# A change to a kernel

A Trainium2 kernel in raw Bass. Each change is traced through the code before it is run; then its result is given, and at the end why.

## The inputs

From the reference program:

~~~python
kernel_name = 'mk_recurrent_d1_jaxref_r4_0cc78c'
_drawn_inputs = setup_inputs
def setup_inputs(seed: int=0):
    np.random.seed(seed)
    _w = jnp.asarray
    def _L0_attn_setup():
        import jax, jax.numpy as jnp
        import numpy as np
        B, S, D = (2, 512, 1024)
        NH, NKV = (32, 8)
        HD = D // NH
        NREP = NH // NKV
        SCALE = HD ** (-0.5)
        key = jax.random.key(seed)
        kx, kq, kk, kv, ko = jax.random.split(key, 5)
        s = 0.02
        return {'x': jax.random.normal(kx, (B, S, D), dtype=jnp.float32), 'wq': jax.random.normal(kq, (D, NH * HD), dtype=jnp.float32) * s, 'wk': jax.random.normal(kk, (D, NKV * HD), dtype=jnp.float32) * s, 'wv': jax.random.normal(kv, (D, NKV * HD), dtype=jnp.float32) * s, 'wo': jax.random.normal(ko, (NH * HD, D), dtype=jnp.float32) * s}
    _L0_attn_in = _L0_attn_setup()
    def _L0_ffn_setup():
        import jax, jax.numpy as jnp
        import numpy as np
        B, S, D, O, E, R = (2, 1024, 1024, 1024, 8, 16)
        TOP_K = 2
        SCALING = 32.0 / 16.0
        key = jax.random.key(seed)
        k = jax.random.split(key, 6)
        x = jax.random.normal(k[0], (B, S, D), dtype=jnp.float32)
        W_base = jax.random.normal(k[1], (O, D), dtype=jnp.float32) * 0.02
        b_base = jax.random.normal(k[2], (O,), dtype=jnp.float32) * 0.02
        W_router = jax.random.normal(k[3], (E, D), dtype=jnp.float32) * 0.01
        lora_A = jax.random.normal(k[4], (E, R, D), dtype=jnp.float32) * (1.0 / np.sqrt(D))
        lora_B = jax.random.normal(k[5], (E, O, R), dtype=jnp.float32) * 0.02
        return {'x': x, 'W_base': W_base, 'b_base': b_base, 'W_router': W_router, 'lora_A': lora_A, 'lora_B': lora_B}
    _L0_ffn_in = _L0_ffn_setup()
    _d = {'L0_attn_x': _L0_attn_in['x'], 'L0_attn_wq': _L0_attn_in['wq'], 'L0_attn_wk': _L0_attn_in['wk'], 'L0_attn_wv': _L0_attn_in['wv'], 'L0_attn_wo': _L0_attn_in['wo'], 'L0_ffn_W_base': _L0_ffn_in['W_base'], 'L0_ffn_b_base': _L0_ffn_in['b_base'], 'L0_ffn_W_router': _L0_ffn_in['W_router'], 'L0_ffn_lora_A': _L0_ffn_in['lora_A'], 'L0_ffn_lora_B': _L0_ffn_in['lora_B']}
    _x0 = _d['L0_attn_x']
    _d['L0_attn_x'] = jax.random.normal(jax.random.fold_in(jax.random.key(seed), 1), (2, 2048, 1024), dtype=_x0.dtype)
    del _x0
    return _d
def setup_inputs(seed=0):
    import zlib
    import numpy as np
    out = dict(_drawn_inputs(seed))
    spreads = {}
    factors = {'L0_attn_wq': 8.0,
     'L0_attn_wk': 8.0,
     'L0_attn_wv': 3.862,
     'L0_attn_wo': 3.914,
     'L0_ffn_W_base': 4.694,
     'L0_ffn_b_base': 25.433,
     'L0_ffn_W_router': 8.0,
     'L0_ffn_lora_A': 8.0,
     'L0_ffn_lora_B': 8.0}
    for name, (base, spread) in spreads.items():
        noise = np.random.default_rng([zlib.crc32(name.encode()), seed]).standard_normal(out[name].shape)
        drawn = base * np.exp(spread * noise) if base else spread * noise
        out[name] = jnp.asarray(drawn.astype(out[name].dtype))
    for name, factor in factors.items():
        out[name] = (out[name] * factor).astype(out[name].dtype)
    return out
~~~

## The kernel

This version passes the check below. Parts that the changes do not touch are left out, as marked.

~~~python
from contextlib import ExitStack
import concourse.bass as bass
from concourse import mybir
FP32 = mybir.dt.float32
FP32R = mybir.dt.float32r
BF16 = mybir.dt.bfloat16
ALU = mybir.AluOpType
ACT = mybir.ActivationFunctionType
AX = mybir.AxisListType
P = 128
B, S, D = 2, 2048, 1024
T = B * S
KT = D // P
NH, NKV, HD = 32, 8, 32
NREP = NH // NKV
SCALE = float(HD) ** -0.5
E, R = 8, 16
EPS = 1e-5
LORA_SCALING = 2.0
MASKED = -1.0e38
CH = 512
TPC = CH // P
NCH = T // CH
CPB = S // CH
NG = B * NKV
NT = T // P
C_V, C_R, C_Q, C_K, C_A = 0, NKV * HD, NKV * HD + E, NKV * HD + E + NH * HD, NKV * HD + E + NH * HD + NKV * HD
WCOLS = C_A + E * R
C_SPLIT = C_Q + 4 * P
class Step:
    def __init__(self, pair, u):
        self.pair, self.u = pair, u
    def lin(self, per_step, offset=0):
        return self.pair * (2 * per_step) + (self.u * per_step + offset)
def wait_apart(engine, semaphore, value, passed):
    engine.wait_ge(semaphore, value)
    engine.sem_inc(passed, 1)
def bcast(ap, axis, count):
    ap = ap.unsqueeze(axis)
    shape = list(ap.shape)
    shape[axis] = count
    return ap.to_broadcast(shape)
def project(nc, x, wall, sc, ident):
    ctx = ExitStack()
    with ctx:
        def sb(name, shape, dt=FP32):
            return ctx.enter_context(nc.sbuf_tensor(name, shape, dt))
        def sem(name):
            return ctx.enter_context(nc.semaphore(name))
        w_hi = sb("w_hi", [P, KT, WCOLS], FP32R)
        w_lo = sb("w_lo", [P, KT, WCOLS], FP32R)
        WPART = max(C_SPLIT, WCOLS - C_SPLIT)
        with nc.sbuf_tensor("w_raw", [P, 8, WPART], FP32) as w_raw:
# ... lines 54 to 73 left out
        acc = [ctx.enter_context(nc.psum_tensor(f"acc{i}", [P, 512], FP32)) for i in range(4)]
        turned = [ctx.enter_context(nc.psum_tensor(f"turned{i}", [P, 512], FP32)) for i in range(4)]
# ... lines 76 to 99 left out
        NA = 16
        NTR = 2 * TPC
        NQ = NH * HD // P
        NK = NKV * HD // P
        NO = NQ + NK + 1
        NLN, NRT = 7, 17
        def w_piece(i):
            half, k = i // KT, i % KT
            c0, c1 = ((0, C_SPLIT), (C_SPLIT, WCOLS))[half]
            slot = i % 8
            return k, slice(c0, c1), slot, w_raw[:, slot, 0:c1 - c0]
        def load_w(engine, i):
            k, cols, slot, raw = w_piece(i)
            engine.dma_start(raw, wall[k * P:(k + 1) * P, cols]).then_inc(w_loaded[slot], 16)
        block = ctx.enter_context(nc.Block())
        def over_chunks(engine, pair_of_chunks):
            with engine.Fori(0, 2) as pair:
                pair_of_chunks(pair, 0, False)
            pair_of_chunks(2, 1, False)
            pair_of_chunks(3, 1, True)
        @block.sync
        def _(sp):
            def load_x(t, m):
                row = m * CH + t * P
                sp.dma_start(x_sb[:, t, :], x[bass.ds(row, P), :] if not isinstance(row, int) else x[row:row + P, :]) \
                  .then_inc(x_loaded[t], 16)
            def store_xt(m, u):
                wait_apart(sp, turn_free, m.lin(NTR, NTR + 4), passed)
                for dst, src in ((sc["xt_hi"], xt_hi[u]), (sc["xt_lo"], xt_lo[u])):
                    for t in range(TPC):
                        sp.dma_start(dst[:, bass.ds(m.lin(TPC, t), 1), :, :].squeeze(1),
                                     src[:, :, t * P:(t + 1) * P].bitcast(FP32)).then_inc(xt_stored[u], 16)
# ... lines 132 to 180 left out
        def _(pool):
            for e in range(E):
                last = nc.gpsimd.memset(rank[:, :, e:e + 1], float(E - e))
            last.then_inc(rank_ready, 1)
        @block.scalar
        def _(act):
            def turn_high(m, u, j):
                t, half = j // 2, j % 2
                act.wait_ge(turn_full, m.lin(NTR, j + 1))
                if j == 0:
                    act.wait_ge(xt_stored[u], m.pair * (16 * 2 * TPC) + 16 * 2 * TPC)
                nc.scalar.activation(xt_hi[u][:, half * 4:half * 4 + 4, t * P:(t + 1) * P],
                                     turned[j % 4][:, :].rearrange("p (k c) -> p k c", k=4), ACT.Copy) \
                    .then_inc(turn_hi, 1)
            def deviation(m):
                act.wait_ge(var_ready, m.lin(1, 1))
                nc.scalar.activation(std[:, :], var[:, :], ACT.Sqrt).then_inc(std_ready, 1)
# ... lines 198 to 241 left out
        def _(dve):
            def linker(sem_, start):
                done = [0]
                def link(ins):
                    done[0] += 1
                    ins.then_inc(sem_, 1)
                    dve.wait_ge(sem_, start(done[0]))
                return link, done
# ... lines 250 to 273 left out
            def turn_low(m, u, j):
                t, half = j // 2, j % 2
                dve.wait_ge(turn_hi, m.lin(NTR, j + 1))
                at = (slice(None), slice(half * 4, half * 4 + 4), slice(t * P, (t + 1) * P))
                nc.vector.tensor_sub(xt_lo[u][at], turned[j % 4][:, :].rearrange("p (k c) -> p k c", k=4),
                                     xt_hi[u][at].bitcast(FP32)).then_inc(turn_free, 1)
# ... lines 280 to 291 left out
            def winner(link, values, best, mask):
                link(nc.vector.tensor_reduce(best, values[:, :, :], AX.X, ALU.max))
                link(nc.vector.tensor_tensor(eq[:, :, :], values[:, :, :], bcast(best, 2, E), ALU.is_equal))
                link(nc.vector.tensor_mul(eq[:, :, :], eq[:, :, :], rank[:, :, :]))
                link(nc.vector.tensor_reduce(top[:, 4, :], eq[:, :, :], AX.X, ALU.max))
                link(nc.vector.tensor_tensor(mask[:, :, :], eq[:, :, :], bcast(top[:, 4, :], 2, E), ALU.is_equal))
            def pair_of_chunks(pair, b, last):
# ... lines 299 to 315 left out
                    nc.vector.tensor_sub(top[:, 2, :], top[:, 1, :], top[:, 0, :]).then_inc(gap_ready, 1)
                    for j in range(NQ + NK):
                        item, use = TPC + j, NO * u + j
                        dve.wait_ge(acc_hi, n.lin(NA, item + 1))
                        nc.vector.scalar_tensor_tensor(out_lo[use % 2][:, :], acc[item % 4][:, :],
                                                       SCALE if j < NQ else 1.0, out_hi[use % 2][:, :].bitcast(FP32),
                                                       ALU.mult, ALU.subtract).then_inc(acc_free, 1)
                        if j < NQ and ahead:
                            turn_low(m, 1 - u, j)
                        if j == 3:
                            dve.wait_ge(ratio_ready, n.lin(1, 1))
                            link(nc.vector.tensor_scalar(top[:, 5, :], top[:, 3, :], 1.0, None, ALU.add))
                            link(nc.vector.reciprocal(top[:, 6, :], top[:, 5, :]))
                            link(nc.vector.tensor_scalar(top[:, 6, :], top[:, 6, :], LORA_SCALING, None, ALU.mult))
                            link(nc.vector.tensor_mul(top[:, 7, :], top[:, 6, :], top[:, 3, :]))
                            link(nc.vector.tensor_mul(first[:, :, :], first[:, :, :], bcast(top[:, 6, :], 2, E)))
                            link(nc.vector.tensor_mul(second[:, :, :], second[:, :, :], bcast(top[:, 7, :], 2, E)))
                            nc.vector.tensor_add(hw[:, :].rearrange("p (t e r) -> p t e r", t=TPC, e=E),
                                                 bcast(first[:, :, :], 3, R), bcast(second[:, :, :], 3, R)) \
                                .then_inc(route_ready, 1)
                            assert done[0] == NRT, done
                    dve.wait_ge(acc_hi, n.lin(NA, NA - 1))
                    nc.vector.tensor_mul(hw[:, :], acc[(NA - 2) % 4][:, :], hw[:, :]).then_inc(acc_free, 2)
                    dve.wait_ge(acc_hi, n.lin(NA, NA))
                    use = NO * u + NO - 1
                    nc.vector.tensor_sub(out_lo[use % 2][:, :], hw[:, :], out_hi[use % 2][:, :].bitcast(FP32)) \
                        .then_inc(hw_lo_ready, 1)
            over_chunks(dve, pair_of_chunks)
        @block.tensor
        def _(pe):
            def turn(m, j):
                t, half = j // 2, j % 2
                pe.wait_ge(xn_ready, m.lin(TPC, t + 1))
                pe.wait_ge(turn_free, m.lin(NTR, j + 1))
                for i in range(4):
                    k = half * 4 + i
                    ins = nc.tensor.transpose(turned[j % 4][:, i * P:(i + 1) * P], x_sb[:, t, k * P:(k + 1) * P], ident[:, :])
                ins.then_inc(turn_full, 1)
            def product(out, lhs, rhs):
                for k in range(KT):
                    (lh, ll), (rh, rl) = lhs(k), rhs(k)
                    nc.tensor.matmul(out, lh, rh, start=(k == 0), stop=False)
                    nc.tensor.matmul(out, lh, rl, start=False, stop=False)
                    ins = nc.tensor.matmul(out, ll, rh, start=False, stop=(k == KT - 1))
                return ins
            zero = Step(0, 0)
            for j in range(NTR):
                turn(zero, j)
            pe.wait_ge(w_lo_ready, KT)
            def pair_of_chunks(pair, b, last):
                for u in range(2):
                    n = Step(pair, u)
                    m = Step(pair, 1) if u == 0 else Step(pair + 1, 0)
                    ahead = not (last and u == 1)
                    def weights(k, c0, c1):
                        return w_hi[:, k, c0:c1], w_lo[:, k, c0:c1]
                    def tokens(k, c0=0, c1=CH):
                        return xt_hi[u][:, k, c0:c1], xt_lo[u][:, k, c0:c1]
                    pe.wait_ge(turn_free, n.lin(NTR, NTR + 4))
                    for t in range(TPC):
                        pe.wait_ge(acc_free, n.lin(NA, t + 1))
                        product(acc[t % 4][:, C_V:C_Q], lambda k: tokens(k, t * P, (t + 1) * P),
                                lambda k: weights(k, C_V, C_Q)).then_inc(acc_full, 1)
                    for j in range(NQ + NK + 1):
                        item = TPC + j
                        c0 = C_Q + j * P
                        if c0 == C_SPLIT:
                            pe.wait_ge(w_lo_ready, 2 * KT)
                        pe.wait_ge(acc_free, n.lin(NA, item + 1))
                        product(acc[item % 4][:, :], lambda k: weights(k, c0, c0 + P), tokens).then_inc(acc_full, 1)
                        if j < NQ and ahead:
                            turn(m, j)
                    pe.wait_ge(route_ready, n.lin(1, 1))
                    pe.wait_ge(acc_free, n.lin(NA, NA))
                    for t in range(TPC):
                        ins = nc.tensor.matmul(acc[(NA - 1) % 4][:, t * P:(t + 1) * P], hw[:, t * P:(t + 1) * P],
                                               ident[:, :], start=True, stop=True)
                    ins.then_inc(acc_full, 1)
            over_chunks(pe, pair_of_chunks)
def pieces_of(c):
    return [(i, h, p) for i in range(TPC) for h in range(NREP) for p in range(c + 1)]
def keys_of(c, i, p):
    return min(CH, (TPC * c + i + 1) * P - CH * p)
def tiles_of(c):
    return [(j, i) for j in range(TPC * (c + 1)) for i in range(max(0, j - TPC * c), TPC)]
TURN_AFTER = 3
NROWS, NCOLS, NPROBS = 4, 3, 11
ROWS = []
for _c in range(CPB):
    for _n, _piece in enumerate(pieces_of(_c)):
        ROWS.append(("S", _c, _n == len(pieces_of(_c)) - 1, _piece))
        if _n == TURN_AFTER - 1:
            ROWS.append(("M", (_c - 1) % CPB))
NSG = len(ROWS)
TILES = [(c, j, i) for c in range(CPB) for j, i in tiles_of(c)]
NTG = len(TILES)
T_OFF = [sum(len(tiles_of(cc)) for cc in range(c)) for c in range(CPB + 1)]
J_OFF = [TPC * c * (c + 1) // 2 for c in range(CPB + 1)]
NJG = J_OFF[CPB]
PER_VISIT = 2
NVG = NJG // PER_VISIT
LEAD = 84
VISIT_AFTER = 3
def tiles_through(c, j):
    return T_OFF[c] + sum(1 for t in tiles_of(c) if t[0] <= j)
def cols_slot(u):
    return u % NCOLS
def before_in(slot_of, count, t):
    return next(p for p in range(t - 1, -count, -1) if slot_of(p % count) == slot_of(t))
def rows_slot(k):
    return k % NROWS
def rows_due(t):
    return LEAD + t * NSG // NTG
ADDS = [[0, 1, 2, 3], [0, 3, 5, 6, 7], [0, 3, 5, 6, 8, 9, 10, 11], [0, 3, 5, 6, 8, 10, 12, 13, 14, 15]]
DMA_ADDS = [[], [1, 2, 4], [1, 2, 4, 7], [1, 2, 4, 7, 9, 11]]
RING = [(c, j) for c in range(CPB) for j in range(TPC * (c + 1)) if j not in ADDS[c][:1] + DMA_ADDS[c][:1]]
NRG = len(RING)
def probs_slot(g):
    return g % NPROBS
def visit_of(c, j):
    return (J_OFF[c] + j) // PER_VISIT
EVENTS = {}
def event(t, kind, c, *details):
    EVENTS.setdefault(t % NTG, []).append((kind, c, t // NTG, *details))
def weighed_at(c, j):
    return tiles_through(c, j - j % PER_VISIT + PER_VISIT - 1) + VISIT_AFTER - 1
for _c in range(CPB):
    for _j in range(0, TPC * (_c + 1), PER_VISIT):
        event(weighed_at(_c, _j), "W", _c, _j)
    event(weighed_at(_c, _j) + 2, "O", _c)
    for _list, _kind in ((ADDS, "A"), (DMA_ADDS, "D")):
        for _j in _list[_c][1:]:
            event(max(tiles_through(_c, _j) - 1, weighed_at(_c, _list[_c][0])), _kind, _c, _j)
for _c in range(CPB):
    _t = weighed_at((_c + 1) % CPB, 0) + (0 if _c + 1 < CPB else NTG)
    event(_t, "Y", _c)
    event(_t + 4, "L1", _c)
    event(_t + 11, "I", _c)
    event(_t + 12, "L2", _c)
    event(_t + 15, "L3", _c)
    event(_t + 19, "N", _c)
    event(_t + 20, "L4", _c)
event(VISIT_AFTER + 2, "K", 0)
COLS = []
for _t in range(NTG):
    COLS.append(("T", _t))
    COLS += [("Y", e[1]) for e in EVENTS.get(_t, []) if e[0] == "Y"]
NUG = len(COLS)
AT_T = [COLS.index(("T", t)) for t in range(NTG)]
AT_Y = [COLS.index(("Y", c)) for c in range(CPB)]
def stage(c):
    order = []
    for t in range(T_OFF[c], T_OFF[c + 1]):
        order.append(("T", t, *TILES[t][1:]))
        for k in range(rows_due(t), rows_due(t + 1)):
            row = ROWS[k % NSG]
            own = k // NSG - (1 if row == ("M", CPB - 1) else 0)
            order.append((row[0], k // NSG, k % NSG, own, *row[1:]))
        for kind, cc, back, *details in EVENTS.get(t, []):
            order.append((kind, cc, back, *details))
    return order
STAGES = [stage(c) for c in range(CPB)]
def of_group_before(op):
    return op[0] not in "TSM" and op[2] == 1
def of_group_after(op):
    return op[0] in "SM" and op[3] == 1
FIRST_ROWS = [k for k in range(LEAD) if ROWS[k] != ("M", CPB - 1)]
NADD = sum(len(a) - 1 for a in ADDS if a)
NDMA = sum(len(a) - 1 for a in DMA_ADDS if a)
def adds_through(c, j):
    return sum(max(0, len(a) - 1) for a in ADDS[:c]) + sum(1 for t in ADDS[c][1:] if t <= j)
def dma_adds_through(c, j):
    return sum(max(0, len(a) - 1) for a in DMA_ADDS[:c]) + sum(1 for t in DMA_ADDS[c][1:] if t <= j)
def attend(nc, sc, ident, ident_r, mask_ji, tri, wb, lb):
    ctx = ExitStack()
    with ctx:
        def sb(name, shape, dt=FP32):
            return ctx.enter_context(nc.sbuf_tensor(name, shape, dt))
        def sem(name):
            return ctx.enter_context(nc.semaphore(name))
        K1 = 3 * HD
        NL = NREP * CH // P
        with nc.sbuf_tensor("gw_raw", [P, KT + 1, D], FP32) as gw_raw:
            pass
        q_st = [sb(f"q_st{i}", [K1 + 1, NREP, CH], FP32R) for i in range(CPB - 1)]
        k_st = [sb("k_st0", [K1 + 1, S], FP32R)]
        sb("gw_raw_end", [P, D])
        q_st.append(sb("q_st_last", [K1 + 1, NREP, CH], FP32R))
        k_st.append(sb("k_st1", [K1 + 1, S], FP32R))
        v_st = [sb(f"v_st{i}", [P, S // P, HD]) for i in range(2)]
        ones = sb("ones", [P, HD])
        probs = [sb(f"probs{i}", [P, NREP, CH]) for i in range(NPROBS)]
        added = [sb(f"added{i}", [P, NREP, CH]) for i in range(2)]
        dma_added = [sb(f"dma_added{i}", [P, NREP, CH]) for i in range(2)]
        row_max = [sb(f"row_max{i}", [P, NREP, TPC, CPB]) for i in range(2)]
        masked_rows = [sb(f"masked_rows{i}", [P, CH], BF16) for i in range(NROWS)]
        shift = sb("shift", [P, NREP * TPC], FP32R)
        row = [sb(f"row{i}", [NREP * TPC, P]) for i in range(2)]
        o_sb = [sb(f"o_sb{i}", [P, CH]) for i in range(2)]
        l_sb = [sb(f"l_sb{i}", [P, CH]) for i in range(2)]
        l_few = [sb(f"l_few{i}", [P, NL]) for i in range(2)]
        l_inv = [sb(f"l_inv{i}", [P, NL]) for i in range(2)]
        rows_ps = [ctx.enter_context(nc.psum_tensor(f"rows_ps{i}", [P, CH], FP32)) for i in range(NROWS)]
        cols_ps = [ctx.enter_context(nc.psum_tensor(f"cols_ps{i}", [P, CH], FP32)) for i in range(NCOLS)]
        o_ps = ctx.enter_context(nc.psum_tensor("o_ps", [P, CH], FP32))
        passed = sem("a_passed")
        passed_rows = sem("a_passed_rows")
        passed_pool = sem("a_passed_pool")
        q_loaded = [sem(f"a_q_loaded{i}") for i in range(CPB)]
        k_loaded = [sem(f"a_k_loaded{i}") for i in range(2)]
        v_loaded = [sem(f"a_v_loaded{i}") for i in range(2)]
        ones_ready = sem("a_ones_ready")
        rows_full = sem("a_rows_full")
        rows_free = sem("a_rows_free")
        shift_ready = sem("a_shift_ready")
        row_moved = [sem(f"a_row_moved{i}") for i in range(2)]
        cols_full = sem("a_cols_full")
        probs_ready = sem("a_probs_ready")
        values_done = sem("a_values_done")
        pool_added = sem("a_pool_added")
        dma_done = sem("a_dma_done")
        chunk_copied = sem("a_chunk_copied")
        l_moved = [sem(f"a_l_moved{i}") for i in range(2)]
        l_inv_ready = sem("a_l_inv_ready")
        l_inv_stored = [sem(f"a_l_inv_stored{i}") for i in range(2)]
        l_spread = [sem(f"a_l_spread{i}") for i in range(2)]
        norm_ready = sem("a_norm_ready")
        o_stored = [sem(f"a_o_stored{i}") for i in range(2)]
        gw_loaded = sem("a_gw_loaded")
        NW = KT + 1
        block = ctx.enter_context(nc.Block())
        NPAIR = NG // 2
        PEEL = 3
        def over_stages(engine, run):
            for c in range(PEEL):
                run(Step(0, 0), c, [op for op in STAGES[c] if not of_group_before(op)])
            with engine.Fori(0, NPAIR - 1) as pair:
                for c in range(PEEL, CPB):
                    run(Step(pair, 0), c, STAGES[c])
                for c in range(CPB):
                    run(Step(pair, 1), c, STAGES[c])
                for c in range(PEEL):
                    run(Step(pair + 1, 0), c, STAGES[c])
            last = NPAIR - 1
            for c in range(PEEL, CPB):
                run(Step(last, 0), c, STAGES[c])
            for c in range(CPB):
                run(Step(last, 1), c, [op for op in STAGES[c] if not of_group_after(op)])
            for c in range(PEEL):
                run(Step(NPAIR, 0), c, [op for op in STAGES[c] if of_group_before(op)])
        def probs_of(c, j):
            if j in ADDS[c][:1]:
                return added[c % 2]
            if j in DMA_ADDS[c][:1]:
                return dma_added[c % 2]
            return probs[probs_slot(RING.index((c, j)))]
        def first_group(n):
            return isinstance(n.pair, int) and n.lin(1) == 0
        def cols_count(n, u):
            if first_group(n):
                return u + 2 if u < AT_Y[CPB - 1] else u + 1
            if isinstance(n.pair, int) and n.lin(1) == NG:
                return n.lin(NUG, 1)
            return n.lin(NUG, u + 1)
        def made_count(n, c, back, j):
            u = AT_T[tiles_through(c, j) - 1]
            return n.lin(NUG, u + 1 - NUG) if back else cols_count(n, u)
        def cols_free_count(n, u):
            if isinstance(n.pair, int) and n.lin(1) == NG:
                return n.lin(NUG, 0)
            before = before_in(cols_slot, NUG, u)
            return None if first_group(n) and before < 0 else cols_count(n, before)
        def weighed_count(n, c, back, j):
            return n.lin(NVG, visit_of(c, j) + 1 - back * NVG)
        def rows_count(n, ahead, k):
            if n is None:
                return k + 2 if k < TURN_AFTER else k + 1
            if isinstance(n.pair, int) and n.lin(1, ahead) == NG:
                return n.lin(NSG, NSG * ahead + 1)
            return n.lin(NSG, NSG * ahead + k + 1)
        def rows_free_count(n, ahead, k):
            if n is None:
                return rows_count(None, 0, k - NROWS)
            if isinstance(n.pair, int) and n.lin(1, ahead) == NG:
                return n.lin(NSG, NSG * ahead)
            return n.lin(NSG, NSG * ahead + before_in(rows_slot, NSG, k) + 1)
        @block.sync
        def _(sp):
            def load_q(n, c):
                for i, part in enumerate(("hi", "lo", "hi")):
                    src = sc["q_" + part].rearrange("b g (h d) c -> (b g) d h c", d=HD)
                    sp.dma_start(q_st[c][i * HD:(i + 1) * HD, :, :].bitcast(FP32),
                                 src[bass.ds(n, 1), :, :, c * CH:(c + 1) * CH].squeeze(0)).then_inc(q_loaded[c], 16)
            def load_kv(n, u):
                for i, part in enumerate(("hi", "hi", "lo")):
                    src = sc["k_" + part].rearrange("b g d c -> (b g) d c")
                    sp.dma_start(k_st[u][i * HD:(i + 1) * HD, :].bitcast(FP32), src[bass.ds(n, 1), :, :].squeeze(0)) \
                      .then_inc(k_loaded[u], 16)
                src = sc["v"].rearrange("b g p c -> (b g) p c")
                sp.dma_start(v_st[u][:, :, :].rearrange("p j d -> p (j d)"), src[bass.ds(n, 1), :, :].squeeze(0)) \
                  .then_inc(v_loaded[u], 16)
            def load_gw(k):
                sp.dma_start(gw_raw[:, k, :], wb[k * P:(k + 1) * P, :] if k < KT else lb[:, :]) \
                  .then_inc(gw_loaded, 16)
            def move_row(count, c):
                sp.wait_ge(rows_free, count)
                sp.dma_start(q_st[c][K1:K1 + 1, :, :].bitcast(FP32), row[c % 2][:, :]).then_inc(row_moved[c % 2], 16)
# ... lines 623 to 631 left out
            def run(n, c, ops):
                last_group = isinstance(n.pair, int) and n.lin(1) == NG - 1
                for op in ops:
                    kind = op[0]
                    if kind == "T" and op[2:] == (0, 0):
                        if c > 0 or not isinstance(n.pair, int) or n.pair > 0 or n.u > 0:
                            wait_apart(sp, probs_ready, made_count(n, c - 1, 0, NJG) if c else n.lin(NUG, 0), passed)
                        if c == 0 or not last_group:
                            load_q(n.lin(1, 0 if c == 0 else 1), (c - 1) % CPB)
# ... lines 641 to 643 left out
                    elif kind == "K":
                        if not isinstance(n.pair, int) or n.pair > 0 or n.u > 0:
                            wait_apart(sp, values_done, n.lin(NVG, 0), passed)
                        if last_group:
                            for k in range(2 * CPB - 2, NW):
                                load_gw(k)
                        else:
                            load_kv(n.lin(1, 1), 1 - n.u)
                    elif kind == "M":
                        move_row(rows_count(n, op[1], op[2]), op[4])
                    elif kind in ("L1", "L2", "L3", "L4"):
                        cc, back = op[1:3]
                        par = cc % 2
                        count = n.lin(CPB, cc + 1 - CPB * back)
                        few = sc["l_inv"][par].rearrange("h (x f) -> (h x) f", f=NL)
                        if kind == "L1":
                            wait_apart(sp, probs_ready, cols_count(n, AT_Y[cc]), passed)
                            sp.dma_start(l_few[par][:, :], l_sb[par][0:P:HD, :].rearrange("h (x f) -> h x f", f=NL)) \
                              .then_inc(l_moved[par], 16)
                        elif kind == "L2":
                            wait_apart(sp, l_inv_ready, count, passed)
                            sp.dma_start(few, l_inv[par][:, :]).then_inc(l_inv_stored[par], 16)
                        elif kind == "L3":
                            wait_apart(sp, l_inv_stored[par], n.lin(32, 16 * (cc // 2 + 1) - 32 * back), passed)
                            for h in range(NREP):
                                sp.dma_start(l_sb[par][h * HD:(h + 1) * HD, :], sc["l_inv"][par, h, :].partition_broadcast(HD)) \
                                  .then_inc(l_spread[par], 16)
                        else:
                            wait_apart(sp, norm_ready, count, passed)
                            dst = sc["o"].rearrange("b g p c -> (b g) p c")
                            sp.dma_start(dst[bass.ds(n.lin(1, -back), 1), :, cc * CH:(cc + 1) * CH].squeeze(0),
                                         o_sb[par][:, :]).then_inc(o_stored[par], 16)
            over_stages(sp, run)
            for s in range(2):
                sp.wait_ge(o_stored[s], 16 + 16 * (CPB * NG // 2))
            sp.wait_ge(gw_loaded, 16 * NW)
        @block.gpsimd
        def _(pool):
            def add(n, c, back, j):
                q0 = max(0, j - TPC * c) * P
                total = added[c % 2]
                pool.wait_ge(probs_ready, made_count(n, c, back, j))
                if j == ADDS[c][1]:
                    pool.wait_ge(values_done, weighed_count(n, c, back, ADDS[c][0]))
                else:
                    pool.wait_ge(pool_added, n.lin(NADD, adds_through(c, j) - 1))
                nc.gpsimd.tensor_tensor(total[:, :, q0:CH], total[:, :, q0:CH], probs_of(c, j)[:, :, q0:CH],
                                        ALU.add).then_inc(pool_added, 1)
            def dma_add(n, c, back, j):
                q0 = max(0, j - TPC * c) * P
                wait_apart(pool, probs_ready, made_count(n, c, back, j), passed_pool)
                if j == DMA_ADDS[c][1]:
                    wait_apart(pool, values_done, weighed_count(n, c, back, DMA_ADDS[c][0]), passed_pool)
                else:
                    wait_apart(pool, dma_done, n.lin(16 * NDMA, 16 * (dma_adds_through(c, j) - 1)), passed_pool)
                pool.dma_start(dma_added[c % 2][:, :, q0:CH], probs_of(c, j)[:, :, q0:CH], accum_op=ALU.add).then_inc(dma_done, 16)
            def run(n, c, ops):
                for op in ops:
                    if op[0] == "A":
                        add(n, *op[1:])
                    elif op[0] == "D":
                        dma_add(n, *op[1:])
                    elif op[0] == "N":
                        _, cc, back = op
                        wait_apart(pool, chunk_copied, n.lin(CPB, cc + 1 - CPB * back), passed_pool)
                        wait_apart(pool, l_spread[cc % 2], n.lin(32 * NREP, 16 * NREP * (cc // 2 + 1) - 32 * NREP * back), passed_pool)
                        nc.gpsimd.tensor_tensor(o_sb[cc % 2][:, :], o_sb[cc % 2][:, :], l_sb[cc % 2][:, :], ALU.mult) \
                            .then_inc(norm_ready, 1)
            over_stages(pool, run)
        @block.tensor
        def _(pe):
            def row_scores(count, k, kbuf, c, i, h, p):
                if count is not None:
                    pe.wait_ge(rows_free, count)
                keys = keys_of(c, i, p)
                nc.tensor.matmul(rows_ps[rows_slot(k)][:, 0:keys], q_st[c][0:K1, h, i * P:(i + 1) * P],
                                 k_st[kbuf][0:K1, CH * p:CH * p + keys], start=True, stop=True).then_inc(rows_full, 1)
            def turn_shift(count, k, chunk_count):
                pe.wait_ge(shift_ready, chunk_count)
                pe.wait_ge(rows_free, count)
                nc.tensor.transpose(rows_ps[rows_slot(k)][0:NREP * TPC, 0:P], shift[:, :].bitcast(FP32), ident[:, :]) \
                    .then_inc(rows_full, 1)
            pe.sem_inc(rows_full, 1)
            pe.sem_inc(cols_full, 1)
            pe.wait_ge(ones_ready, 1)
            pe.wait_ge(q_loaded[0], 48)
            pe.wait_ge(k_loaded[0], 48)
            for k in FIRST_ROWS:
                free = rows_free_count(None, 0, k) if k >= NROWS else None
                if ROWS[k][0] == "S":
                    _, chunk, _, piece = ROWS[k]
                    if piece == pieces_of(chunk)[0]:
                        pe.wait_ge(q_loaded[chunk], 48)
                    row_scores(free, k, 0, chunk, *piece)
                else:
                    turn_shift(free, k, ROWS[k][1] + 1)
            def weigh(n, cc, back, j0):
                steps = TPC * (cc + 1)
                vbuf = (n.u + back) % 2
                if j0 == 0:
                    if cc > 0 or not isinstance(n.pair, int) or n.pair > 0 or n.u > 0:
                        pe.wait_ge(chunk_copied, n.lin(CPB, cc - CPB * back))
                    if cc == 0:
                        pe.wait_ge(v_loaded[vbuf], n.pair * 16 + 16)
                pe.wait_ge(probs_ready, made_count(n, cc, back, j0 + PER_VISIT - 1))
                for j in range(j0, j0 + PER_VISIT):
                    q0 = max(0, j - TPC * cc) * P
                    for h in range(NREP):
                        ins = nc.tensor.matmul(o_ps[h * HD:(h + 1) * HD, q0:CH], v_st[vbuf][:, j, :],
                                               probs_of(cc, j)[:, h, q0:CH], start=(j == 0), stop=(j == steps - 1),
                                               tile_position=(0, h * HD))
                ins.then_inc(values_done, 1)
            def row_sums(n, cc, back):
                bank = cols_ps[cols_slot(AT_Y[cc])]
                pe.wait_ge(probs_ready, cols_free_count(n, AT_Y[cc]))
                pe.wait_ge(pool_added, n.lin(NADD, adds_through(cc, NJG) - back * NADD))
                parts = [added[cc % 2]]
                if DMA_ADDS[cc]:
                    pe.wait_ge(dma_done, n.lin(16 * NDMA, 16 * (dma_adds_through(cc, NJG) - back * NDMA)))
                    parts.append(dma_added[cc % 2])
                for k, part in enumerate(parts):
                    for h in range(NREP):
                        ins = nc.tensor.matmul(bank[h * HD:(h + 1) * HD, :], ones[:, :], part[:, h, :],
                                               start=(k == 0), stop=(k == len(parts) - 1), tile_position=(0, h * HD))
                ins.then_inc(cols_full, 1)
            def run(n, c, ops):
                for op in ops:
                    kind = op[0]
                    if kind == "S":
                        _, ahead, k, own, chunk, _, piece = op
                        if piece == pieces_of(chunk)[0]:
                            pe.wait_ge(q_loaded[chunk], n.lin(48, 48 * (1 + ahead)))
                            if chunk == 0:
                                pe.wait_ge(k_loaded[(n.u + ahead) % 2], n.pair * 48 + 48 * (1 + (n.u + ahead) // 2))
                        row_scores(rows_free_count(n, ahead, k), k, (n.u + ahead) % 2, chunk, *piece)
                    elif kind == "M":
                        _, ahead, k, own, chunk = op
                        turn_shift(rows_free_count(n, ahead, k), k, n.lin(CPB, CPB * own + chunk + 1))
                    elif kind == "T":
                        t, j, i = op[1:]
                        if (j, i) == (0, 0):
                            pe.wait_ge(row_moved[c % 2], n.lin(32, 16 * (c // 2 + 1)))
                        if cols_free_count(n, AT_T[t]) is not None:
                            pe.wait_ge(probs_ready, cols_free_count(n, AT_T[t]))
                        diagonal = j == TPC * c + i
                        into = cols_ps[cols_slot(AT_T[t])][:, :].rearrange("p (h q) -> p h q", h=NREP)
                        ins = nc.tensor.matmul(into, k_st[n.u][:, j * P:(j + 1) * P], q_st[c][:, :, i * P:(i + 1) * P],
                                               start=True, stop=not diagonal)
                        if diagonal:
                            ins = nc.tensor.matmul(into, ident_r[:, :], mask_ji[:, :, :], start=False, stop=True)
                        ins.then_inc(cols_full, 1)
                    elif kind == "W":
                        weigh(n, *op[1:])
                    elif kind == "Y":
                        row_sums(n, *op[1:])
            over_stages(pe, run)
        @block.scalar
        def _(act):
            act.sem_inc(probs_ready, 1)
            def run(n, c, ops):
                for op in ops:
                    kind = op[0]
                    if kind == "T":
                        t, j, i = op[1:]
                        act.wait_ge(cols_full, cols_count(n, AT_T[t]))
                        if i == max(0, j - TPC * c):
                            if (c, j) in RING:
                                g = before_in(probs_slot, NRG, RING.index((c, j)))
                                back = 1 if g < 0 else 0
                                if not (back and first_group(n)):
                                    cb, jb = RING[g % NRG]
                                    act.wait_ge(values_done, weighed_count(n, cb, back, jb))
                                    if jb in ADDS[cb]:
                                        act.wait_ge(pool_added, n.lin(NADD, adds_through(cb, jb) - back * NADD))
                                    if jb in DMA_ADDS[cb]:
                                        act.wait_ge(dma_done, n.lin(16 * NDMA, 16 * (dma_adds_through(cb, jb) - back * NDMA)))
                            elif c >= 2 or not first_group(n):
                                act.wait_ge(cols_full, cols_count(n, AT_Y[c - 2] if c >= 2 else AT_Y[c + 2] - (0 if c == 1 else NUG)))
                        nc.scalar.activation(probs_of(c, j)[:, :, i * P:(i + 1) * P],
                                             cols_ps[cols_slot(AT_T[t])][:, :].rearrange("p (h q) -> p h q", h=NREP), ACT.Exp) \
                            .then_inc(probs_ready, 1)
                    elif kind == "Y":
                        cc, back = op[1:3]
                        act.wait_ge(cols_full, cols_count(n, AT_Y[cc]))
                        act.wait_ge(o_stored[cc % 2], n.lin(32, 16 * (cc // 2) + 16 - 32 * back))
                        nc.scalar.activation(l_sb[cc % 2][:, :], cols_ps[cols_slot(AT_Y[cc])][:, :], ACT.Copy) \
                            .then_inc(probs_ready, 1)
                    elif kind == "O":
                        cc, back = op[1:3]
                        act.wait_ge(o_stored[cc % 2], n.lin(32, 16 * (cc // 2) + 16 - 32 * back))
                        act.wait_ge(values_done, n.lin(NVG, J_OFF[cc + 1] // PER_VISIT - back * NVG))
                        nc.scalar.activation(o_sb[cc % 2][:, :], o_ps[:, :], ACT.Copy).then_inc(chunk_copied, 1)
            over_stages(act, run)
        @block.vector
        def _(dve):
            def piece_max(full, k, c, i, h, p):
                into = row_max[c % 2][:, h, i, p:p + 1]
                bank = rows_ps[rows_slot(k)]
                if p < c:
                    dve.wait_ge(rows_full, full)
                    nc.vector.tensor_reduce(into, bank[:, :], AX.X, ALU.max).then_inc(rows_free, 1)
                    return
                keys = keys_of(c, i, p)
                wait_apart(dve, rows_full, full, passed_rows)
                nc.vector.tensor_tensor_reduce(masked_rows[rows_slot(k)][:, 0:keys], bank[:, 0:keys], tri[:, CH - keys:CH],
                                               1.0, MASKED, ALU.add, ALU.max, into).then_inc(rows_free, 1)
            def shifts(chunk, free):
                dve.wait_ge(rows_free, free)
                nc.vector.tensor_reduce(shift[:, :], row_max[chunk % 2][:, :, :, 0:chunk + 1].rearrange("p h i c -> p (h i) c"),
                                        AX.X, ALU.max, negate=True).then_inc(shift_ready, 1)
            def row_out(full, k, par):
                dve.wait_ge(rows_full, full)
                nc.vector.tensor_copy(row[par][:, :], rows_ps[rows_slot(k)][0:NREP * TPC, 0:P]).then_inc(rows_free, 1)
            nc.vector.memset(ones[:, :], 1.0)
            for i in range(2):
                ins = nc.vector.memset(k_st[i][K1:K1 + 1, :].bitcast(FP32), 1.0)
            ins.then_inc(ones_ready, 1)
            dve.sem_inc(rows_free, 1)
            for k in FIRST_ROWS:
                count = rows_count(None, 0, k)
                if ROWS[k][0] == "S":
                    _, chunk, last, piece = ROWS[k]
                    piece_max(count, k, chunk, *piece)
                    if last:
                        shifts(chunk, count)
                else:
                    row_out(count, k, ROWS[k][1] % 2)
            def run(n, c, ops):
                for op in ops:
                    kind = op[0]
                    if kind == "S":
                        _, ahead, k, own, chunk, last, piece = op
                        count = rows_count(n, ahead, k)
                        piece_max(count, k, chunk, *piece)
                        if last:
                            shifts(chunk, count)
                    elif kind == "M":
                        _, ahead, k, own, chunk = op
                        row_out(rows_count(n, ahead, k), k, chunk % 2)
                    elif kind == "I":
                        cc, back = op[1:3]
                        dve.wait_ge(l_moved[cc % 2], n.lin(32, 16 * (cc // 2 + 1) - 32 * back))
                        nc.vector.reciprocal(l_inv[cc % 2][:, :], l_few[cc % 2][:, :]).then_inc(l_inv_ready, 1)
            over_stages(dve, run)
        return gw_raw
def gate(nc, b_base, sc, w_raw, wo, ow_hi, ow_lo):
    ctx = ExitStack()
    with ctx:
        def sb(name, shape, dt=FP32):
            return ctx.enter_context(nc.sbuf_tensor(name, shape, dt))
        def sem(name):
            return ctx.enter_context(nc.semaphore(name))
        NW = KT + 1
        HALF = D // 2
        w_hi = sb("gw_hi", [P, NW, D], FP32R)
        w_lo = sb("gw_lo", [P, NW, D], FP32R)
        ow_raw = sb("ow_raw", [P, 2, D])
        bias = sb("g_bias", [P, D])
        t_hi = [sb(f"g_t_hi{i}", [P, NW, P], FP32R) for i in range(2)]
        t_lo = [sb(f"g_t_lo{i}", [P, NW, P], FP32R) for i in range(2)]
        z = sb("g_z", [P, 2, HALF])
        th = sb("g_th", [P, 2, HALF])
        g = sb("g_g", [P, 2, HALF])
        acc = [ctx.enter_context(nc.psum_tensor(f"g_acc{i}", [P, HALF], FP32)) for i in range(2)]
        passed = sem("g_passed")
        w_hi_ready = sem("g_w_hi_ready")
        w_lo_ready = sem("g_w_lo_ready")
        ow_loaded = [sem(f"g_ow_loaded{i}") for i in range(2)]
        bias_loaded = sem("g_bias_loaded")
        ow_hi_ready = sem("g_ow_hi_ready")
        ow_lo_ready = sem("g_ow_lo_ready")
        t_loaded = [sem(f"g_t_loaded{i}") for i in range(2)]
        acc_full = sem("g_acc_full")
        z_ready = sem("g_z_ready")
        th_ready = sem("g_th_ready")
        g_ready = sem("g_g_ready")
        g_stored = [sem(f"g_g_stored{i}") for i in range(2)]
        block = ctx.enter_context(nc.Block())
        NPAIR = NT // 2
        @block.sync
        def _(sp):
            for s in g_stored:
                sp.sem_inc(s, 16)
            sp.dma_start(bias[:, :], b_base.partition_broadcast(P)).then_inc(bias_loaded, 16)
            def load(i, u):
                for part, dst in (("hi", t_hi[u]), ("lo", t_lo[u])):
                    sp.dma_start(dst[:, 0:KT, :].bitcast(FP32), sc["xt_" + part][:, bass.ds(i, 1), :, :].squeeze(1)) \
                      .then_inc(t_loaded[u], 16)
                    sp.dma_start(dst[:, KT, :].bitcast(FP32), sc["hw_" + part][:, bass.ds(i * P, P)]) \
                      .then_inc(t_loaded[u], 16)
            def pair_of_tiles(pair, last):
                for u in range(2):
                    n = Step(pair, u)
                    for half in range(2):
                        wait_apart(sp, g_ready, n.lin(2, half + 1), passed)
                        sp.dma_start(sc["g"][bass.ds(n.lin(P), P), half * HALF:(half + 1) * HALF], g[:, half, :]) \
                          .then_inc(g_stored[half], 16)
                    if not last:
                        load(n.lin(1, 2), u)
# ... lines 943 to 951 left out
            def load_ow(k):
                act.dma_start(ow_raw[:, k % 2, :], wo[k * P:(k + 1) * P, :]).then_inc(ow_loaded[k % 2], 16)
            def tanhs(n):
                for half in range(2):
                    act.wait_ge(z_ready, n.lin(2, half + 3))
                    nc.scalar.activation(th[:, half, :], z[:, half, :], ACT.Tanh, scale=0.5).then_inc(th_ready, 1)
# ... lines 958 to 976 left out
            def silu(n):
                for half in range(2):
                    dve.wait_ge(acc_full, n.lin(2, half + 1))
                    nc.vector.tensor_add(z[:, half, :], acc[half][:, :], bias[:, half * HALF:(half + 1) * HALF]) \
                        .then_inc(z_ready, 1)
                    dve.wait_ge(th_ready, n.lin(2, half + 1))
                    dve.wait_ge(g_stored[half], n.lin(16, 16))
                    nc.vector.scalar_tensor_tensor(g[:, half, :], th[:, half, :], 1.0, z[:, half, :], ALU.add, ALU.mult) \
                        .then_inc(g_ready, 1)
# ... lines 986 to 1001 left out
            def step(u, half, k):
                cols = slice(half * HALF, (half + 1) * HALF)
                nc.tensor.matmul(acc[half][:, :], t_hi[u][:, k, :], w_hi[:, k, cols], start=(k == 0), stop=False)
                nc.tensor.matmul(acc[half][:, :], t_hi[u][:, k, :], w_lo[:, k, cols], start=False, stop=False)
                return nc.tensor.matmul(acc[half][:, :], t_lo[u][:, k, :], w_hi[:, k, cols], start=False, stop=(k == NW - 1))
            def tile(n):
                pe.wait_ge(t_loaded[n.u], n.pair * 64 + 64)
                for half in range(2):
                    pe.wait_ge(z_ready, n.lin(2, half + 1))
                    for k in range(NW):
                        ins = step(n.u, half, k)
                    ins.then_inc(acc_full, 1)
# ... lines 1014 to 1025 left out
def output(nc, x, sc, out, w_hi, w_lo):
    ctx = ExitStack()
    with ctx:
        def sb(name, shape, dt=FP32):
            return ctx.enter_context(nc.sbuf_tensor(name, shape, dt))
        def sem(name):
            return ctx.enter_context(nc.semaphore(name))
        HALF = D // 2
# ... lines 1034 to 1040 left out
        acc = [ctx.enter_context(nc.psum_tensor(f"o_acc{i}", [P, HALF], FP32)) for i in range(2)]
# ... lines 1042 to 1051 left out
        NPAIR = NT // 2
# ... lines 1053 to 1057 left out
            def load(i, b, u):
                sp.dma_start(o_raw[u][:, :, :], o_src[:, b, :, bass.ds(i * P - b * S, P)]).then_inc(t_loaded[u], 16)
                sp.dma_start(x_sb[:, u, :], x[bass.ds(i * P, P), :]).then_inc(xg_loaded[u], 16)
                sp.dma_start(g_sb[:, u, :], sc["g"][bass.ds(i * P, P), :]).then_inc(xg_loaded[u], 16)
            def pair_of_tiles(pair, b, last):
                for u in range(2):
                    n = Step(pair, u)
                    for half in range(2):
                        wait_apart(sp, y_ready, n.lin(2, half + 1), passed)
                        sp.dma_start(out[bass.ds(n.lin(P), P), half * HALF:(half + 1) * HALF], y[:, half, :]) \
                          .then_inc(y_stored[half], 16)
                    if not last:
                        load(n.lin(1, 2), b, u)
# ... lines 1071 to 1080 left out
        def _(act):
            def high(n, u):
                act.wait_ge(t_loaded[u], n.pair * 16 + 16)
                nc.scalar.activation(t_hi[u][:, :, :], o_raw[u][:, :, :], ACT.Copy).then_inc(t_hi_ready, 1)
            high(Step(0, 0), 0)
            high(Step(0, 1), 1)
            with act.Fori(0, NPAIR - 1) as pair:
                for u in range(2):
                    act.wait_ge(acc_full, Step(pair, u).lin(2, 2))
                    high(Step(pair + 1, u), u)
        @block.vector
        def _(dve):
            def low(n, u):
                dve.wait_ge(t_hi_ready, n.lin(1, 1))
                nc.vector.tensor_sub(t_lo[u][:, :, :], o_raw[u][:, :, :], t_hi[u][:, :, :].bitcast(FP32)) \
                    .then_inc(t_lo_ready, 1)
# ... lines 1097 to 1131 left out
def program(nc, x, wall, wo, wb, b_base, lb, out):
    def scratch(name, *shape):
        return nc.dram_tensor("scratch_" + name, shape, FP32, kind="Internal").ap()
# ... lines 1135 to 1144 left out
    with ExitStack() as ctx:
        ident = ctx.enter_context(nc.sbuf_tensor("ident", [P, P], FP32))
        tri = ctx.enter_context(nc.sbuf_tensor("tri", [P, CH], FP32))
        ident_r = ctx.enter_context(nc.sbuf_tensor("ident_r", [P, P], FP32R))
        mask_ji = ctx.enter_context(nc.sbuf_tensor("mask_ji", [P, NREP, P], FP32R))
        made = ctx.enter_context(nc.semaphore("made"))
        rounded = ctx.enter_context(nc.semaphore("rounded"))
        with nc.sbuf_tensor("plain_ji", [P, NREP, P], FP32) as plain_ji, nc.Block() as block:
# ... lines 1153 to 1166 left out
            def _(dve):
                dve.wait_ge(made, 5 + NREP)
                nc.vector.tensor_copy(ident_r[:, :], ident[:, :]).then_inc(rounded, 1)
                nc.vector.tensor_copy(mask_ji[:, :, :], plain_ji[:, :, :]).then_inc(rounded, 1)
                dve.wait_ge(rounded, 2)
        project(nc, x, wall, sc, ident)
        gw_raw = attend(nc, sc, ident, ident_r, mask_ji, tri, wb, lb)
        ow_hi = ctx.enter_context(nc.sbuf_tensor("ow_hi", [P, KT, D], FP32R))
        ctx.enter_context(nc.sbuf_tensor("ow_hi_end", [P, D], FP32))
        ow_lo = ctx.enter_context(nc.sbuf_tensor("ow_lo", [P, KT, D], FP32R))
        gate(nc, b_base, sc, gw_raw, wo, ow_hi, ow_lo)
        output(nc, x, sc, out, ow_hi, ow_lo)
def kernel(L0_attn_x, L0_attn_wq, L0_attn_wk, L0_attn_wv, L0_attn_wo, L0_ffn_W_base, L0_ffn_b_base, L0_ffn_W_router,
# ... lines 1180 to 1193 left out
    args = [nc.dram_tensor("in_" + k, a.shape, FP32, kind="ExternalInput").ap() for k, a in arrays.items()]
    out = nc.dram_tensor("out", (T, D), FP32, kind="ExternalOutput").ap()
# ... lines 1196 to 1199 left out
~~~

## The check

Each version is built for the chip and then run in the instruction-level simulator with its race detector on. The run must end, and the outputs must be finite and agree with the reference within bounds. A version can fail by a data race, a semaphore race, a deadlock, NaN or inf, wrong values, a read of memory that it has not written, or a refusal by the build. The simulator fills memory that was never written with NaN and refuses most reads of bytes that still belong to an earlier tile. The race detector takes semaphore waits and drains, with what follows from them, as order. Queue order serves between TensorE's matmuls and transposes, except in the row-tile case below; on another engine it does not order a compute instruction's write after an earlier compute instruction's read, whatever the distance. It also counts as data races, when nothing orders them, two engines on one PSUM bank and 32-partition quadrant, reads included; two matmuls from different row tiles of one tiling mode into one bank and quadrant; and two Pool instructions in which different Q7 cores both read or both write the same 16 partitions, the cores being counted from each operand's start partition. A wait on an engine's compute instruction covers its earlier compute instructions. Most reads of SBUF or PSUM bytes last written under another tensor's name are refused, padding included.

## Change 1, to the kernel above

~~~diff
--- before.py
+++ after.py
@@ -412,7 +412,7 @@
 T_OFF = [sum(len(tiles_of(cc)) for cc in range(c)) for c in range(CPB + 1)]
 J_OFF = [TPC * c * (c + 1) // 2 for c in range(CPB + 1)]
 NJG = J_OFF[CPB]
-PER_VISIT = 2
+PER_VISIT = 4
 NVG = NJG // PER_VISIT
 LEAD = 84
 VISIT_AFTER = 3
@@ -440,13 +440,6 @@
 def weighed_at(c, j):
     return tiles_through(c, j - j % PER_VISIT + PER_VISIT - 1) + VISIT_AFTER - 1
 for _c in range(CPB):
-    for _j in range(0, TPC * (_c + 1), PER_VISIT):
-        event(weighed_at(_c, _j), "W", _c, _j)
-    event(weighed_at(_c, _j) + 2, "O", _c)
-    for _list, _kind in ((ADDS, "A"), (DMA_ADDS, "D")):
-        for _j in _list[_c][1:]:
-            event(max(tiles_through(_c, _j) - 1, weighed_at(_c, _list[_c][0])), _kind, _c, _j)
-for _c in range(CPB):
     _t = weighed_at((_c + 1) % CPB, 0) + (0 if _c + 1 < CPB else NTG)
     event(_t, "Y", _c)
     event(_t + 4, "L1", _c)
@@ -455,6 +448,13 @@
     event(_t + 15, "L3", _c)
     event(_t + 19, "N", _c)
     event(_t + 20, "L4", _c)
+for _c in range(CPB):
+    for _j in range(0, TPC * (_c + 1), PER_VISIT):
+        event(weighed_at(_c, _j), "W", _c, _j)
+    event(weighed_at(_c, _j) + 2, "O", _c)
+    for _list, _kind in ((ADDS, "A"), (DMA_ADDS, "D")):
+        for _j in _list[_c][1:]:
+            event(max(tiles_through(_c, _j) - 1, weighed_at(_c, _list[_c][0])), _kind, _c, _j)
 event(VISIT_AFTER + 2, "K", 0)
 COLS = []
 for _t in range(NTG):
~~~

### Trace

1. The diff by hunk, without judgement.
   - `PER_VISIT` goes from 2 to 4. This alters `NVG`, `visit_of`, `weighed_at`, the `values_done` counts and event times derived from them.
   - The first loop over `W`, `O`, `A` and `D` leaves its place.
   - The same loop returns after the loop over `Y`, `L1`, `I`, `L2`, `L3`, `N` and `L4`. Events that share a t now list Y before W. `COLS`, `AT_Y` and the rotation through `cols_ps` follow the new times. No tile changes shape.

2. Visit arithmetic. `T_OFF` = 0, 10, 36, 78, 136 and `J_OFF` = 0, 4, 12, 24, 40, so `NVG` = 10.
   - The O counts `J_OFF[cc + 1] // PER_VISIT` are 1, 3, 6, 10, all exact.
   - `weighed_at` gives 12 for chunk 0; 28, 38 for chunk 1; 54, 70, 80 for chunk 2; and 96, 112, 128, 138 for chunk 3. The last falls at t=2 with back 1.
   - O lands at 14, 40, 82 and 140 (t=4, back 1). W(1,0) at 28 waits `chunk_copied` from O(0) at 14, so `o_ps` is copied before it restarts.

3. Does K overwrite `v_st` too early? K is at t=5 and waits `values_done` at `n.lin(NVG, 0)`. The preceding group's last W is at t=2, its tenth visit. That wait covers it.

4. Can longer visits starve the `probs` ring? `NRG` = 33 and `NPROBS` = 11, so entry g waits for entry g-11.
   - g=11 is (2,4), starting at tile 52; g=0 was weighed at 12.
   - g=26 is (3,9), starting at 114; g=15 = (2,8) was weighed at 80.
   - g=32 is (3,15), tile 135; g=21 = (3,4) was weighed at 112.
   - Across the wrap, g=7 = (1,6) starts at 169; g=29 = (3,12) is weighed at 138.
   
   Every sampled visit precedes the reuse in PE's program, so the ring holds.

5. Are the adds still behind the weighing? `ADDS[0]` adds all sit at t=12, and the first waits `values_done` for visit 1. PE reaches W(0,0) at t=12 without waiting for those adds. In the first group this runs, because the back-1 Y is filtered out by `of_group_before`.

6. Y times: Y(0)=28, Y(1)=54, Y(2)=96, and Y(3)=12+136, which is t=12 with back 1. Before the change Y(3) stood at t=9. In `COLS`, T0..T12 now have u=0..12, Y(3) has u=13 and T13 has u=14. `NUG` = 140. Formerly Y(3) was u=10, ahead of T10, the first tile of chunk 1. Now it stands after T10, T11 and T12.

7. Who waits on Y(3)? Tile (1,0) is `ADDS[1][:1]`, so `probs_of(1,0)` is `added[1]`, which chunk 3's row sums of the preceding group read. On ScalarE, T10 has c=1, j=0, i=0 and is not in `RING`. It therefore takes `elif c >= 2 or not first_group(n):` and waits `cols_full` for `AT_Y[c + 2]`, meaning u=13. In the first group this is skipped.

8. Can PE issue Y(3) while ScalarE stands before T10's Exp? In the second group (`n` = `Step(pair, 1)`, pair 0), ScalarE waits for `cols_full` ≥ 140+13+1 = 154.
   - `cols_full` starts from a `sem_inc` of 1. The first group, without its back-1 Y, adds 139, giving 140.
   - T0 raises it to 141, T9 to 150, T10 to 151, T11 to 152 and T12 to 153. T12 needs only the Exp of u=9, so PE may get that far.
   - Y(3) would make it 154. `row_sums` first executes `pe.wait_ge(probs_ready, cols_free_count(n, AT_Y[cc]))`. `before_in` for u=13 (slot 1) passes u=12 (slot 0) and u=11 (slot 2) and returns u=10 (slot 1). The count is 140+10+1 = 151.

9. `probs_ready` also starts at 1 and reaches 140 after the first group. T0's Exp makes it 141 and T9's makes it 150. Value 151 comes only from T10's Exp, the instruction ScalarE holds behind `cols_full` ≥ 154. PE therefore waits for ScalarE at 151 while ScalarE waits for PE at 154. Only ScalarE increments `probs_ready` and only PE increments `cols_full`. No other engine breaks the cycle. In the old layout Y(3) at u=10 waited for u=7, so the loop was open.

10. Does the hunk reordering help? At t=12 Y(3) precedes W(0,0). Putting W first would leave both waits unchanged, since the cycle comes from Y(3) following T10 in the same bank.

11. The checked counts order the first group's visits, adds and copies, and no storage grows. The certain fault is the wait cycle at the first tile of chunk 1 in the second group, on every schedule. The forecast is a deadlock; whether the build or the simulator reports it, the class is the same.

Verdict before the run: it deadlocks (chance of passing: 2 in 100).

### Result

The version deadlocked.

~~~text
DeadlockException: Deadlock detected!
simulate(): machine quiescent with 8 timeline(s) still parked — deadlock:
  Core 0: PE waits for ACT, ACT waits for PE.
  The program has branches, so an instruction said to be still to come may never run.
  Core 0: PE is stuck at I-7963 (RegisterAlu, just before kernel.py:766): a_probs_ready (Sem156) is 150 and must be >= 151. ACT I-11451 (Activation, kernel.py:822) adds 1 on each pass of its loop, and ACT is stuck in that loop at I-11831; 479 more instructions would add to it.
  Core 0: ACT is stuck at I-11831 (Activation, kernel.py:822): a_cols_full (Sem155) is 153 and must be >= 154. PE I-7201 (Matmult, kernel.py:790) adds 1 on each pass of its loop, and PE is stuck in that loop at I-7963; 479 more instructions would add to it.
  Core 0: SP is stuck at I-5287 (DMACopy, kernel.py:622): a_rows_free (Sem151) is 263 and must be >= 267. DVE I-17146 (ISA, kernel.py:848) adds 1 on each pass of its loop, and DVE is stuck in that loop at I-14320; 478 more instructions would add to it.
  Core 0: DVE is stuck at I-14320 (TensorReduce, kernel.py:844): a_rows_full (Sem150) is 263 and must be >= 264. PE I-7207 (Matmult, kernel.py:719) adds 1 on each pass of its loop, and PE is stuck in that loop at I-7963; 478 more instructions would add to it.
  Core 0: PL is stuck at I-5897 (TensorTensor, kernel.py:690): a_values_done (Sem157) is 10 and must be >= 11. PE I-7240 (Matmult,
~~~

## Trying a fix

Steps 8 and 9 found this fault: PE stands at `a_probs_ready` 150, needing 151, and ACT at `a_cols_full` 153, needing 154. The SP, DVE and PL lines follow from it. The repair must place Y(3) before T10, keeping four-tile visits and Y ahead of W.

~~~diff
--- before.py
+++ after.py
@@ -441,5 +441,6 @@
     return tiles_through(c, j - j % PER_VISIT + PER_VISIT - 1) + VISIT_AFTER - 1
 for _c in range(CPB):
-    _t = weighed_at((_c + 1) % CPB, 0) + (0 if _c + 1 < CPB else NTG)
+    _t = min(weighed_at((_c + 1) % CPB, 0) + (0 if _c + 1 < CPB else NTG),
+             T_OFF[(_c + 2) % CPB] - 1 + (0 if _c + 2 < CPB else NTG))
     event(_t, "Y", _c)
     event(_t + 4, "L1", _c)
~~~

The caps are 35, 77, 135 and 145, so only Y(3) moves, from 148 to 145: t=9, u=10. It then needs only the Exp of u=7. Its L4 falls at t=29, before O(1) at 40, and chunk 3's adds end by 135. Y(c) still precedes W(c+1,0), which orders the DMA adds. The sampled ring reuses do not move. A race newly exposed by four-tile visits remains the risk, but the recounted orders make a pass likely. Chance of passing: 90 in 100.

The patched version passed the check.

The run confirms that keeping Y(3) ahead of T10 cures the cycle; the patched version was not run on a chip. All visits stay at four key tiles and Y stays ahead of W, so nothing of the change is given up and no wait is added. "only Y(3) moves" is false: `L1`, `I`, `L2`, `L3`, `N` and `L4` are placed from the same `_t`, so all of chunk 3's chain moves three tiles earlier. The caps for the other chunks do not bind, so the run tests only that of Y(3). "The repair must place Y(3) before T10" is stricter than the code asks: right after T10 (u=11) or T11 (u=12), Y(3) would wait only for the Exp of u=8 or u=9, and this cycle would be open as well. Neither place was run.

## Why change 1 failed

The rule comes from the code and the message: two waits deadlock when the next increment that each needs, and every later one, lies behind the other wait. Before the change, `weighed_at(0, 0)` was 7 + 2 = 9, which placed Y(3) ahead of the tile whose buffer it releases. Nothing in the code tied `Y` to that tile; the order held only through the values of `PER_VISIT` and `VISIT_AFTER`.

A chip obeys the same semaphores and would hang; the Trainium skill's "Debugging Trainium Hangs" names unsatisfiable waits as a cause. Not run on a chip.

The trace in hindsight. The forecast was right. Steps 6 to 9 decided it, and they hold against the message. Step 10 is supported, since the patched version also lists `Y` before `W`; the opposite order with a visit of 4 was not run. Step 4 sampled visit times only and left out the ring's add waits; the patched version keeps four-tile visits for all chunks and passes, which removes that doubt for this schedule. No deciding step rested on left-out lines.

To carry over. When a change moves an event in a static schedule shared by two engines, recompute its place against the tile whose buffer it must release, and check that the bank it reuses does not wait for that same tile.
